# A change to a kernel

A Trainium2 kernel in Tile for eight cores. Each change is traced through the code before it is run; then its result is given, and at the end why.

## The reference

~~~python
import numpy as np
import jax
import jax.numpy as jnp
def _softmax(x, axis=-1):
    return jax.nn.softmax(x, axis=axis)
def _gelu(x):
    return jax.nn.gelu(x, approximate=True)
def _silu(x):
    return jax.nn.silu(x)
def _sigmoid(x):
    return jax.nn.sigmoid(x)
def _layernorm(x, axis=-1, eps=1e-05):
    m = jnp.mean(x, axis=axis, keepdims=True)
    v = jnp.var(x, axis=axis, keepdims=True)
    return (x - m) / jnp.sqrt(v + eps)
def _scatter_add(tgt, idx, src, axis=0):
    return tgt.at[idx].add(src)
def _segment_sum(src, seg, n):
    return jax.ops.segment_sum(src, seg, n)
kernel_name = 'mk_macaron_d1_jaxref_r8_b718cc'
def setup_float32(seed: int=0):
    np.random.seed(seed)
    _w = jnp.asarray
    def _L0_attn_setup():
        import jax, jax.numpy as jnp
        import numpy as np
        import math
        D_MODEL = 128
        N_HEADS = 16
        D_HEAD = D_MODEL // N_HEADS
        MAX_SEQ_LEN = 256
        BASE = 10000.0
        def _rope_tables(L):
            pos = jnp.arange(L, dtype=jnp.float32)[:, None]
            freqs = jnp.exp(-math.log(BASE) * jnp.arange(0, D_HEAD, 2, dtype=jnp.float32) / D_HEAD)
            angles = pos * freqs
            return (jnp.sin(angles), jnp.cos(angles))
        def _apply_rope(x, sin, cos):
            s = sin[None, :, None, :]
            c = cos[None, :, None, :]
            x_even, x_odd = (x[..., ::2], x[..., 1::2])
            rot_even = x_even * c - x_odd * s
            rot_odd = x_even * s + x_odd * c
            return jnp.stack([rot_even, rot_odd], axis=-1).reshape(x.shape)
        key = jax.random.key(0)
        k0, k1, k2, k3, k4 = jax.random.split(key, 5)
        B, L = (2, 256)
        scale = 1.0 / math.sqrt(D_MODEL)
        return {'x': jax.random.normal(k0, (B, L, D_MODEL), dtype=jnp.float32), 'W_q': jax.random.normal(k1, (D_MODEL, D_MODEL), dtype=jnp.float32) * scale, 'W_k': jax.random.normal(k2, (D_MODEL, D_MODEL), dtype=jnp.float32) * scale, 'W_v': jax.random.normal(k3, (D_MODEL, D_MODEL), dtype=jnp.float32) * scale, 'W_o': jax.random.normal(k4, (D_MODEL, D_MODEL), dtype=jnp.float32) * scale}
    _L0_attn_in = _L0_attn_setup()
    def _L0_ffn_setup():
        import jax, jax.numpy as jnp
        import numpy as np
        B, S, H, F, E = (1, 256, 128, 256, 8)
        def _swiglu(x, wg, wu, wd):
            return jax.nn.silu(x @ wg.T) * (x @ wu.T) @ wd.T
        key = jax.random.key(0)
        ks = jax.random.split(key, 8)
        sc = 1.0 / np.sqrt(H)
        scf = 1.0 / np.sqrt(F)
        return {'hidden_states': jax.random.normal(ks[0], (B, S, H), jnp.float32), 'gate_w': jax.random.normal(ks[1], (E, H), jnp.float32) * sc, 'shared_gate': jax.random.normal(ks[2], (F, H), jnp.float32) * sc, 'shared_up': jax.random.normal(ks[3], (F, H), jnp.float32) * sc, 'shared_down': jax.random.normal(ks[4], (H, F), jnp.float32) * scf, 'r_gate': jax.random.normal(ks[5], (E, F, H), jnp.float32) * sc, 'r_up': jax.random.normal(ks[6], (E, F, H), jnp.float32) * sc, 'r_down': jax.random.normal(ks[7], (E, H, F), jnp.float32) * scf}
    _L0_ffn_in = _L0_ffn_setup()
    _d = {'L0_attn_x': _L0_attn_in['x'], 'L0_attn_W_q': _L0_attn_in['W_q'], 'L0_attn_W_k': _L0_attn_in['W_k'], 'L0_attn_W_v': _L0_attn_in['W_v'], 'L0_attn_W_o': _L0_attn_in['W_o'], 'L0_ffn_gate_w': _L0_ffn_in['gate_w'], 'L0_ffn_shared_gate': _L0_ffn_in['shared_gate'], 'L0_ffn_shared_up': _L0_ffn_in['shared_up'], 'L0_ffn_shared_down': _L0_ffn_in['shared_down'], 'L0_ffn_r_gate': _L0_ffn_in['r_gate'], 'L0_ffn_r_up': _L0_ffn_in['r_up'], 'L0_ffn_r_down': _L0_ffn_in['r_down']}
    _x0 = _d['L0_attn_x']
    _d['L0_attn_x'] = jax.random.normal(jax.random.fold_in(jax.random.key(0), 1), (8, 256, 128), dtype=_x0.dtype)
    del _x0
    return _d
def reference_float32(L0_attn_x, L0_attn_W_q, L0_attn_W_k, L0_attn_W_v, L0_attn_W_o, L0_ffn_gate_w, L0_ffn_shared_gate, L0_ffn_shared_up, L0_ffn_shared_down, L0_ffn_r_gate, L0_ffn_r_up, L0_ffn_r_down):
    def _L0_attn_ref(x, W_q, W_k, W_v, W_o):
        import jax, jax.numpy as jnp
        import numpy as np
        import math
        D_MODEL = 128
        N_HEADS = 16
        D_HEAD = D_MODEL // N_HEADS
        MAX_SEQ_LEN = 256
        BASE = 10000.0
        def _rope_tables(L):
            pos = jnp.arange(L, dtype=jnp.float32)[:, None]
            freqs = jnp.exp(-math.log(BASE) * jnp.arange(0, D_HEAD, 2, dtype=jnp.float32) / D_HEAD)
            angles = pos * freqs
            return (jnp.sin(angles), jnp.cos(angles))
        def _apply_rope(x, sin, cos):
            s = sin[None, :, None, :]
            c = cos[None, :, None, :]
            x_even, x_odd = (x[..., ::2], x[..., 1::2])
            rot_even = x_even * c - x_odd * s
            rot_odd = x_even * s + x_odd * c
            return jnp.stack([rot_even, rot_odd], axis=-1).reshape(x.shape)
        B, L, _ = x.shape
        sin, cos = _rope_tables(L)
        q = (x @ W_q.T).reshape(B, L, N_HEADS, D_HEAD)
        k = (x @ W_k.T).reshape(B, L, N_HEADS, D_HEAD)
        v = (x @ W_v.T).reshape(B, L, N_HEADS, D_HEAD)
        q = _apply_rope(q, sin, cos)
        k = _apply_rope(k, sin, cos)
        scores = jnp.einsum('blhd,bshd->bhls', q, k) / math.sqrt(D_HEAD)
        weights = jax.nn.softmax(scores, axis=-1)
        out = jnp.einsum('bhls,bshd->blhd', weights, v).reshape(B, L, D_MODEL)
        return out @ W_o.T
    def _L0_ffn_ref(hidden_states, gate_w, shared_gate, shared_up, shared_down, r_gate, r_up, r_down):
        import jax, jax.numpy as jnp
        import numpy as np
        B, S, H, F, E = (1, 256, 128, 256, 8)
        def _swiglu(x, wg, wu, wd):
            return jax.nn.silu(x @ wg.T) * (x @ wu.T) @ wd.T
        b, s, h = hidden_states.shape
        x = hidden_states.reshape(-1, h)
        shared_out = _swiglu(x, shared_gate, shared_up, shared_down)
        logits = x @ gate_w.T
        top_id = jnp.argmax(logits, axis=-1)
        score = jax.nn.sigmoid(jnp.max(logits, axis=-1))
        xs = x * score[:, None]
        def body(acc, ws):
            wg, wu, wd, e = ws
            xe = jnp.where((top_id == e)[:, None], xs, 0.0)
            return (acc + _swiglu(xe, wg, wu, wd), None)
        acc0 = jnp.zeros_like(x)
        routed_out, _ = jax.lax.scan(body, acc0, (r_gate, r_up, r_down, jnp.arange(E)))
        return (shared_out + routed_out).reshape(b, s, h)
    x = L0_attn_x
    x = x + 0.5 * _L0_ffn_ref(_layernorm(x, axis=-1), L0_ffn_gate_w, L0_ffn_shared_gate, L0_ffn_shared_up, L0_ffn_shared_down, L0_ffn_r_gate, L0_ffn_r_up, L0_ffn_r_down)
    x = x + _L0_attn_ref(_layernorm(x, axis=-1), L0_attn_W_q, L0_attn_W_k, L0_attn_W_v, L0_attn_W_o)
    x = x + 0.5 * _L0_ffn_ref(_layernorm(x, axis=-1), L0_ffn_gate_w, L0_ffn_shared_gate, L0_ffn_shared_up, L0_ffn_shared_down, L0_ffn_r_gate, L0_ffn_r_up, L0_ffn_r_down)
    return x
_drawn_inputs = setup_float32
def setup_float32(seed=0):
    import zlib
    import numpy as np
    out = dict(_drawn_inputs(seed))
    spreads = {}
    factors = {}
    for name, (base, spread) in spreads.items():
        noise = np.random.default_rng([zlib.crc32(name.encode()), seed]).standard_normal(out[name].shape)
        drawn = base * np.exp(spread * noise) if base else spread * noise
        out[name] = jnp.asarray(drawn.astype(out[name].dtype))
    for name, factor in factors.items():
        out[name] = (out[name] * factor).astype(out[name].dtype)
    return out
def setup_inputs():
    return {k: jnp.asarray(v).astype(jnp.bfloat16) for k, v in setup_float32(0).items()}
def reference(**inputs):
    out = reference_float32(**{k: v.astype(jnp.float32) for k, v in inputs.items()})
    return jax.tree.map(lambda v: v.astype(jnp.bfloat16), out)
~~~

## The kernel

This version passes the check below.

~~~python
import math
import numpy as np
import concourse.bass as bass
from concourse import mybir
from concourse.libnrt import ArmIdentity
from concourse.kernels.custom_comms.operand import get_peer_info
A = mybir.AluOpType
F = mybir.ActivationFunctionType
X = mybir.AxisListType.X
BF = mybir.dt.bfloat16
F16 = mybir.dt.float16
F32 = mybir.dt.float32
U32 = mybir.dt.uint32
H = 128
NE = 8
EPS = 1e-5
CAP = 64
NS = NE * CAP
SAFE = (70.0 * 8.0**0.5) ** 2
GROUPS = [list(range(8))]
ET = mybir.EngineType
def input_shard_spec():
    return {"L0_attn_x": (("core_a", "core_b", "hbm"), None, None)}
def _tables():
    import ml_dtypes
    d = np.arange(H) % 8
    freq = np.exp(-math.log(10000.0) * (2.0 * (d // 2)) / 8.0)
    col = np.arange(256)
    pos = 2 * (col % 128) + col // 128
    ang = freq[:, None] * pos[None, :]
    c = np.cos(ang)
    s = np.sin(ang) * np.where(d % 2 == 0, -1.0, 1.0)[:, None]
    sc = 8.0**-0.25
    cs = np.stack([c * sc, c * sc, s * sc, s * sc], axis=1).reshape(H, 4 * 256)
    i = np.arange(H)
    jm = np.stack([i % 32 // 8 == j for j in range(4)], axis=1)
    jm = np.where(jm, SAFE, -1.0)
    slots = np.tile(CAP * np.arange(NE), (H, 2))
    experts = np.tile(np.arange(NE), (H, 1))
    id1 = np.concatenate([np.eye(H), jm, experts, slots], axis=1)
    swap = np.eye(H)[i ^ 1]
    block = i[:, None] // 8 == i[None, :] // 8
    before = i[:, None] < i[None, :]
    id2 = np.concatenate([before, block, swap], axis=1)
    return [t.astype(ml_dtypes.bfloat16) for t in (id1, id2, cs)]
class Ctx:
    pass
def kernel(tc, ins, outs):
    nc = tc.nc
    V, S, P, T = nc.vector, nc.scalar, nc.gpsimd, nc.tensor
    out = outs[0]
    id1_np, id2_np, cs_np = _tables()
    id1_d = nc.inline_tensor(id1_np, name="mk_const_id1")
    id2_d = nc.inline_tensor(id2_np, name="mk_const_id2")
    cb_d = nc.inline_tensor(cs_np, name="mk_const_cs")
    with (
        tc.sbuf_pool(name="w", bufs=1) as wp,
        tc.sbuf_pool(name="f1", bufs=1) as sp1,
        tc.sbuf_pool(name="at", bufs=1) as sp2,
        tc.sbuf_pool(name="f3", bufs=1) as sp3,
    ):
        pools = (sp1, sp2, sp3)
        k = Ctx()
        def wt(name, shape, dt=BF):
            return wp.tile(shape, dt, name=name)
        k.x = wt("x", [128, 2, H])
        id1 = wt("id1", [128, 156])
        id2 = wt("id2", [128, 384])
        cb = wt("cb", [128, 1024])
        cf = wt("cf", [128, 12], F32)
        gw = wt("gw", [8, H])
        sgn = wt("sgn", [128, 2, 128])
        sun = wt("sun", [128, 2, 128])
        sdn = wt("sdn", [128, 256])
        wn = wt("wn", [128, 4, 128])
        sgT = wt("sgT", [128, 1, 256])
        suT = wt("suT", [128, 1, 256])
        sdT = wt("sdT", [128, 2, 128])
        rgT = wt("rgT", [128, 1, 2048])
        ruT = wt("ruT", [128, 1, 2048])
        rdT = wt("rdT", [128, 2, 1024])
        wT = wt("wT", [128, 4, 128])
        xin = ins["L0_attn_x"][:, :, :].rearrange("b t h -> (b t) h")
        nc.sync.dma_start(out=k.x[:], in_=xin.rearrange("(p j) h -> p j h", j=2))
        def tr(t, ap, eng=nc.sync):
            eng.dma_start_transpose(out=t[:], in_=ap)
        nc.scalar.dma_start(out=id1[:], in_=id1_d[:, :])
        P.dma_start(out=gw[:], in_=ins["L0_ffn_gate_w"][:, :])
        nc.scalar.dma_start(out=sgn[:], in_=ins["L0_ffn_shared_gate"][:, :].rearrange("(p f) h -> p f h", f=2))
        nc.sync.dma_start(out=sun[:], in_=ins["L0_ffn_shared_up"][:, :].rearrange("(p f) h -> p f h", f=2))
        P.dma_start(out=id2[:], in_=id2_d[:, :])
        nc.sync.dma_start(out=sdn[:], in_=ins["L0_ffn_shared_down"][:, :])
        tr(ruT, ins["L0_ffn_r_up"][:, :, :].rearrange("e f h -> (e f) h"))
        tr(rgT, ins["L0_ffn_r_gate"][:, :, :].rearrange("e f h -> (e f) h"))
        tr(rdT, ins["L0_ffn_r_down"][:, :, :].rearrange("e h f -> (e h) f"))
        for i, w in enumerate("qkvo"):
            nc.sync.dma_start(out=wn[:, i], in_=ins["L0_attn_W_" + w][:, :])
        nc.sync.dma_start(out=cb[:], in_=cb_d[:, :])
        ident = id1[:, 0:128]
        slot0 = id1[:, 140:156]
        before = id2[:, 0:128]
        block = id2[:, 128:256]
        swap = id2[:, 256:384]
        ctab = cb[:, 0:512].rearrange("p (a t) -> p a t", a=2)
        stab = cb[:, 512:1024].rearrange("p (a t) -> p a t", a=2)
        limit = cf[:, 0:4]
        experts = cf[:, 4:12]
        mh = wt("mh", [128, 2], F32)
        V.memset(mh[:], -0.5)
        mhalf = mh[:]
        wqT, wkT, wvT, woT = (wT[:, i] for i in range(4))
        every = wt("every", [128, 8, 256])
        junk = wt("junk", [128, 512])
        V.memset(junk[:], 0.0)
        preload = wt("preload", [128, 1], F32)
        S.activation(preload[:], junk[:, 0:1], F.Silu)
        ones = wt("ones", [128, 128])
        V.memset(ones[:], 1.0)
        vaug = wt("vaug", [128, 2, 16, 9])
        V.memset(vaug[:], 1.0)
        iota = wt("iota", [128, NS], F16)
        P.iota(iota[:], pattern=[[1, NS]], base=0, channel_multiplier=0, allow_small_or_imprecise_dtypes=True)
        gwT = wt("gwT", [128, 8])
        nsg = wt("nsg", [128, 8], F32)
        gwc = wt("gwc", [8, 128], F32)
        gws = wt("gws", [8, 1], F32)
        gwn = wt("gwn", [8, 2, 128])
        gwT2 = wt("gwT2", [128, 2, 8])
        wog = wt("wog", [128, 2, 8])
        wsw = wt("wsw", [128, 2, 128])
        m8b = wt("m8b", [128, 2, 8], F32)
        lgs = wt("lgs", [128, 2, 8], F32)
        ixb_ = wt("ixb_", [128, 2, 8], U32)
        def warm(dst, n, cols=512):
            for _ in range(n):
                T.matmul(dst[:, 0:cols], lhsT=junk[:, 0:128], rhs=junk[:, 0:cols], start=True, stop=True, skip_group_check=True)
        def stats(sp, xt, n):
            st = sp.tile([128, 2, 6], F32, name=f"st{n}")
            mv = sp.tile([128, 2, 2], F32, name=f"mv{n}")
            rs = sp.tile([128, 2], F32, name=f"rs{n}")
            ve = sp.tile([128, 2], F32, name=f"ve{n}")
            for j in range(2):
                V.bn_stats(st[:, j], xt[:, j])
            for j in range(2):
                V.bn_aggr(mv[:, j], st[:, j])
            V.tensor_scalar(ve[:], mv[:, :, 1], EPS, None, A.add)
            P.tensor_tensor(rs[:], ve[:], mhalf, A.pow)
            return mv, rs
        def pick(lg, m8, ix):
            for j in range(2):
                V.max(m8[:, j], lg[:, j])
            for j in range(2):
                V.max_index(ix[:, j], m8[:, j], lg[:, j])
        def ffn(xt, n, out_dt, lgin=None):
            first = n == 1
            sp = pools[n - 1]
            with tc.psum_pool(name=f"fp{n}", bufs=1, reuse_waits="tile") as pp:
                def ps(name, tag, shape, dt=F32):
                    bufs = {"misc": 1, "gu": 4}.get(tag, 1)
                    return pp.tile(shape, dt, name=f"{name}{n}", tag=tag, bufs=bufs)
                def sb(name, shape, dt=BF):
                    return sp.tile(shape, dt, name=f"{name}{n}")
                accf = ps("warm", "acc", [128, 512])[:]
                if first:
                    m8, ix = sb("m8", [128, 2, 8], F32), sb("ix", [128, 2, 8], U32)
                    warm(accf, 5)
                    px = ps("px", "gu", [128, 2, 128], BF)
                    xT = sb("xT", [128, 2, 128])
                    for j in range(2):
                        T.transpose(px[:, j], xt[:, j], ident)
                    S.copy(xT[:], px[:])
                    pg = ps("pg", "misc", [128, 8], BF)
                    T.transpose(pg[:], gw[:], ident[0:8, 0:8])
                    warm(accf, 1)
                else:
                    m8, ix = m8b, ixb_
                mv, rs = stats(sp, xt, n)
                y = sb("y", [128, 2, H])
                for j in range(2):
                    P.tensor_scalar(y[:, j], xt[:, j], mv[:, j, 0:1], rs[:, j : j + 1], A.subtract, A.mult)
                if not first:
                    pick(lgin, m8, ix)
                if first:
                    V.tensor_copy(cf[:], id1[:, 128:140])
                    V.tensor_copy(gwT[:], pg[:])
                    center_gate()
                    lg = ps("lg", "gu", [128, 3, 8])
                    for j in range(2):
                        T.matmul(lg[:, j], lhsT=xT[:, j], rhs=gwT[:], start=True, stop=True)
                    T.matmul(lg[:, 2], lhsT=ones[:], rhs=gwT[:], start=True, stop=True)
                    p1 = ps("p1", "gu", [128, 6, 128], BF)
                    for f in range(2):
                        T.transpose(p1[:, f], sgn[:, f], ident)
                        T.transpose(p1[:, 2 + f], sun[:, f], ident)
                        T.transpose(p1[:, 4 + f], sdn[:].rearrange("p (c f) -> p f c", f=2)[:, f], ident)
                    warm(accf, 1)
                    S.copy(sgT[:, 0], p1[:, 0:2].rearrange("p a b -> p (a b)"))
                    S.copy(suT[:, 0], p1[:, 2:4].rearrange("p a b -> p (a b)"))
                    S.copy(sdT[:], p1[:, 4:6])
                    L = sb("L", [128, 2, 8], F32)
                    V.tensor_scalar(nsg[:], lg[:, 2], -1.0, None, A.mult)
                    for j in range(2):
                        V.scalar_tensor_tensor(L[:, j], nsg[:], mv[:, j, 0:1], lg[:, j], A.mult, A.add)
                    pick(L, m8, ix)
                oh = sb("oh", [128, 2, 8])
                sel = sb("sel", [128, 2, 8], F32)
                slot = sb("slot", [128, 2], F32)
                flag = sb("flag", [1, 1], mybir.dt.int32)
                z = sb("z", [128, 2], F32)
                th = sb("th", [128, 2], F32)
                rss = sb("rss", [128, 2], F32)
                D = sb("D", [128, 2, NS])
                ys = sb("ys", [128, 2, H])
                V.tensor_tensor(
                    oh[:], experts[:, None, :].broadcast_to([128, 2, 8]), ix[:, :, 0:1].broadcast_to([128, 2, 8]), A.is_equal
                )
                pos = ps("pos", "misc", [128, 3, 8])
                ohf = oh[:].rearrange("p j e -> p (j e)")
                posf = pos[:, 0:2].rearrange("p j e -> p (j e)")
                T.matmul(posf, lhsT=ident, rhs=slot0, start=True, stop=False, skip_group_check=True)
                T.matmul(posf, lhsT=before, rhs=ohf, start=False, stop=False, skip_group_check=True)
                T.matmul(pos[:, 1], lhsT=ones[:], rhs=oh[:, 0], start=False, stop=True, skip_group_check=True)
                for j in range(2):
                    T.matmul(pos[:, 2], lhsT=ones[:], rhs=oh[:, j], start=False, stop=(j == 1), skip_group_check=True)
                V.tensor_tensor(z[:], m8[:, :, 0], rs[:], A.mult)
                S.activation(th[:], z[:], F.Tanh, scale=0.5)
                warm(accf, 2 if first else 3)
                V.tensor_tensor(sel[:], oh[:], pos[:, 0:2], A.mult)
                V.tensor_reduce(flag[:], pos[0:1, 2], X, A.max)
                V.tensor_reduce(slot[:], sel[:], X, A.add)
                V.scalar_tensor_tensor(rss[:], th[:], 1.0, rs[:], A.add, A.mult)
                keep = sb("keep", [128, 1], F32)
                P.memset(keep[:], 1.0)
                dT = ps("dT", "acc", [128, 2, 4, 128], BF)
                Dt = sb("Dt", [128, 2, 4, 128])
                nb = sb("nb", [128, 1], F32)
                def flip(j):
                    for r in range(4):
                        T.transpose(dT[:, j, r], D[:, j, r * 128 : r * 128 + 128], ident)
                V.tensor_scalar(D[:, 0], iota[:], slot[:, 0:1], None, A.is_equal)
                V.scalar_tensor_tensor(nb[:], mv[:, 1, 0:1], -1.0, rss[:, 1:2], A.mult, A.mult)
                V.tensor_scalar(D[:, 1], iota[:], slot[:, 1:2], None, A.is_equal)
                V.tensor_scalar(ys[:, 0], xt[:, 0], mv[:, 0, 0:1], rss[:, 0:1], A.subtract, A.mult)
                S.activation(ys[:, 1], xt[:, 1], F.Identity, bias=nb[:], scale=rss[:, 1:2])
                rv = nc.values_load(flag[:], min_val=0, max_val=256)
                with tc.If(rv > CAP):
                    routed_exact(sb, ps, xt, ix, ys, keep)
                for j in range(2):
                    flip(j)
                pT = ps("pT", "misc", [128, 2, 128], BF)
                yT = sb("yT", [128, 2, 128])
                V.tensor_scalar(
                    Dt[:].rearrange("p a b c -> p (a b c)"), dT[:].rearrange("p a b c -> p (a b c)"), keep[:], None, A.mult
                )
                yTf = yT[:].rearrange("p j t -> p (j t)")
                xe = sb("xe", [128, NS])
                hf = NS // 2
                for q in range(2):
                    pe = ps(f"pe{q}", ("gs", "us")[q], [128, hf])
                    c = slice(q * hf, q * hf + hf)
                    for j in range(2):
                        T.matmul(pe[:], lhsT=ys[:, j], rhs=D[:, j, c], start=(j == 0), stop=(j == 1))
                    S.activation(xe[:, c], pe[:], F.Copy, scale=0.5)
                for j in range(2):
                    T.transpose(pT[:, j], y[:, j], ident)
                V.tensor_copy(yT[:], pT[:])
                ss = sb("ss", [128, 2, 256])
                hs = sb("hs", [128, 2, 256])
                h = sb("h", [128, 2, 2, hf])
                sg = sb("sg", [128, 2, 2, hf])
                ob = sb("ob", [128, 4, 128])
                def expand(t, w, q, f):
                    for i in range(4):
                        e = q * 4 + i
                        c = e * 256 + f * 128
                        T.matmul(
                            t[:, i * CAP : i * CAP + CAP], lhsT=w[:, 0, c : c + 128], rhs=xe[:, e * CAP : e * CAP + CAP],
                            start=True, stop=True,
                        )
                gs = ps("gs", "gs", [128, 2, 256])
                us = ps("us", "us", [128, 2, 256])
                def shared(t, w):
                    for f in range(2):
                        T.matmul(t[:, f], lhsT=w[:, 0, f * 128 : f * 128 + 128], rhs=yTf, start=True, stop=True)
                for q in range(2):
                    for f in range(2):
                        tags = ("acc", "misc") if (q, f) == (1, 0) else ("gu", "gu")
                        g = ps("g", tags[0], [128, hf])
                        u = ps("u", tags[1], [128, hf])
                        expand(g, rgT, q, f)
                        S.activation(sg[:, q, f], g[:], F.Silu)
                        expand(u, ruT, q, f)
                        V.tensor_tensor(h[:, q, f], sg[:, q, f], u[:], A.mult)
                        if (q, f) == (0, 1):
                            shared(gs, sgT)
                        elif (q, f) == (1, 1):
                            shared(us, suT)
                S.activation(ss[:], gs[:], F.Silu)
                for j in range(2):
                    c = slice(j * 128, j * 128 + 128)
                    V.tensor_tensor(hs[:, :, c], ss[:, :, c], us[:, :, c], A.mult)
                acc = [ps("acc0", "acc", [128, 128]), ps("acc1", "gs", [128, 128])]
                o = [ps(f"o{q}", "gu", [128, 2, 128]) for q in range(2)]
                def down(t, q, f):
                    for i in range(4):
                        e = q * 4 + i
                        b = (e % 2) * CAP
                        T.matmul(
                            t[b : b + CAP, i // 2], lhsT=h[:, q, f, i * CAP : i * CAP + CAP],
                            rhs=rdT[:, f, e * 128 : e * 128 + 128], start=(f == 0 and i < 2), stop=(f == 1),
                            tile_position=(0, b), skip_group_check=True,
                        )
                def scatter(j, q):
                    for r in range(2 * q, 2 * q + 2):
                        T.matmul(acc[j][:], lhsT=Dt[:, j, r], rhs=ob[:, r], start=(r == 0), stop=(r == 3))
                for q in range(2):
                    for f in range(2):
                        down(o[q], q, f)
                    S.copy(ob[:, 2 * q : 2 * q + 2], o[q][:])
                for j in range(2):
                    scatter(j, 0)
                for j in range(2):
                    for fs in range(2):
                        T.matmul(acc[j][:], lhsT=hs[:, fs, j * 128 : j * 128 + 128], rhs=sdT[:, fs], start=False, stop=False)
                for j in range(2):
                    scatter(j, 1)
                if first:
                    prep_late(ps)
                xo = wt(f"xo{n}", [128, 2, H], out_dt)
                for j in range(2):
                    V.scalar_tensor_tensor(xo[:, j], acc[j][:], 0.5, xt[:, j], A.mult, A.add)
            return xo
        def routed_exact(sb, ps, xt, ix, ys, keep):
            idf = sb("idf", [128, 2], F32)
            dg = sb("dg", [128, 2, 128])
            ixs = sb("ixs", [128, 256])
            yst = sb("yst", [128, 256])
            M = sb("M", [128, 256])
            xm = sb("xm", [128, 256])
            sg = sb("sgx", [128, 256])
            h = sb("hx", [128, 2, 256])
            V.memset(keep[:], 0.0)
            V.tensor_copy(idf[:], ix[:, :, 0])
            pt = ps("xt", "misc", [128, 2, 128], BF)
            pi = ps("xi", "gu", [128, 2, 128])
            gu = ps("xg", "gu", [128, 2, 256])
            for j in range(2):
                V.tensor_scalar(dg[:, j], ident, idf[:, j : j + 1], None, A.mult)
                T.transpose(pt[:, j], ys[:, j], ident)
                T.matmul(pi[:, j], lhsT=ones[:], rhs=dg[:, j], start=True, stop=True)
            V.tensor_scalar(yst[:], pt[:].rearrange("p j t -> p (j t)"), 0.5, None, A.mult)
            V.tensor_copy(ixs[:], pi[:].rearrange("p j t -> p (j t)"))
            with tc.For_i(0, NE) as e:
                V.tensor_scalar(M[:], ixs[:], experts[:, bass.ds(e, 1)], None, A.is_equal)
                V.tensor_tensor(xm[:], yst[:], M[:], A.mult)
                for f in range(2):
                    c = bass.ds(e * 256 + f * 128, 128)
                    T.matmul(gu[:, 0], lhsT=rgT[:, 0, c], rhs=xm[:], start=True, stop=True)
                    T.matmul(gu[:, 1], lhsT=ruT[:, 0, c], rhs=xm[:], start=True, stop=True)
                    S.activation(sg[:], gu[:, 0], F.Silu)
                    V.tensor_tensor(h[:, f], sg[:], gu[:, 1], A.mult)
                for j in range(2):
                    for f in range(2):
                        T.matmul(
                            pi[:, j], lhsT=h[:, f, j * 128 : j * 128 + 128], rhs=rdT[:, f, bass.ds(e * 128, 128)],
                            start=(f == 0), stop=(f == 1),
                        )
                    V.scalar_tensor_tensor(xt[:, j], pi[:, j], 0.5, xt[:, j], A.mult, A.add)
        late = {}
        def prep_late(ps):
            p2 = ps("p2", "gu", [128, 4, 128], BF)
            p3 = ps("p3", "gu", [128, 2, 128])
            pg = ps("pg2", "misc", [128, 2, 8], BF)
            for i in range(2):
                T.transpose(pg[:, i], gwn[:, i], ident[0:8, 0:8])
            S.copy(gwT2[:], pg[:])
            for i in range(4):
                T.transpose(p2[:, i], wn[:, i], ident)
            for i in range(2):
                T.matmul(p3[:, i], lhsT=wn[:, i], rhs=swap, start=True, stop=True)
            S.activation(preload[:], ones[:, 0:1], F.Exp)
            S.copy(wT[:], p2[:])
            S.copy(wsw[:], p3[:])
        def center_gate():
            V.tensor_reduce(gws[:], gw[:], X, A.add)
            P.tensor_scalar(gws[:], gws[:], 1.0 / H, None, A.mult)
            P.tensor_tensor(gwc[:], gw[:], gws[:].broadcast_to([8, 128]), A.subtract)
            P.tensor_copy(gwn[:, 0], gwc[:])
            P.tensor_tensor(gwn[:, 1], gwc[:], gwn[:, 0], A.subtract)
        def attn(xt):
            n = 2
            sp = pools[1]
            with tc.psum_pool(name="ap", bufs=1, reuse_waits="tile") as pp:
                def sb(name, shape, dt=BF):
                    return sp.tile(shape, dt, name=f"a_{name}")
                def ps(name, tag, shape, dt=F32):
                    return pp.tile(shape, dt, name=f"p_{name}", tag=tag, bufs={"s": 3, "m": 2}[tag])
                t1, t2, q, sq = (sb(nm, [128, 2, 256]) for nm in ("t1", "t2", "q", "sq"))
                km = sb("km", [128, 4, 256])
                E = sb("E", [128, 4, 4, 2, 256])
                a = sb("a", [128, 2, H])
                mv, rs = stats(sp, xt, n)
                P.memset(every[:], 0.0)
                junkp = ps("junk", "s", [128, 512])[:]
                pw = ps("wog", "m", [128, 8])
                for i in range(2):
                    T.matmul(pw[:], lhsT=wn[:, 3], rhs=gwT2[:, i], start=(i == 0), stop=(i == 1))
                warm(junkp, 6)
                xc = sb("xc", [128, 2, H])
                dg = sb("dg", [128, 2, 128])
                yT = sb("yT", [128, 2, 128])
                for j in range(2):
                    V.tensor_scalar(xc[:, j], xt[:, j], mv[:, j, 0:1], None, A.subtract)
                V.tensor_copy(wog[:, 0], pw[:])
                V.tensor_tensor(wog[:, 1], pw[:], wog[:, 0], A.subtract)
                for j in range(2):
                    V.tensor_scalar(dg[:, j], ident, rs[:, j : j + 1], None, A.mult)
                py = ps("yT", "m", [128, 2, 128])
                for j in range(2):
                    T.matmul(py[:, j], lhsT=xc[:, j], rhs=dg[:, j], start=True, stop=True)
                warm(junkp, 2)
                S.copy(yT[:], py[:])
                yTf = yT[:].rearrange("p j t -> p (j t)")
                pa, pb = [None] * 2, [None] * 2
                for i, plain in ((1, wkT), (0, wqT)):
                    pb[i] = ps(f"pb{i}", "s", [128, 256])
                    T.matmul(pb[i][:], lhsT=wsw[:, i], rhs=yTf, start=True, stop=True)
                    pa[i] = ps(f"pa{i}", "s" if i else "m", [128, 256])
                    T.matmul(pa[i][:], lhsT=plain, rhs=yTf, start=True, stop=True)
                def rope1(i):
                    V.tensor_tensor(t1[:, i], ctab[:, i], pa[i][:], A.mult)
                def rope2(i):
                    V.tensor_tensor(t2[:, i], stab[:, i], pb[i][:], A.mult)
                def rope(i):
                    V.tensor_tensor(q[:, i], t1[:, i], t2[:, i], A.add)
                n2 = ps("n2", "m", [128, 2, 256])
                nm2 = sb("nm2", [128, 2], F32)
                jg = sb("jg", [128, 4], F32)
                for i in (1, 0):
                    S.activation(sq[:, i], pa[i][:], F.Square)
                    T.matmul(n2[:, i], lhsT=block, rhs=sq[:, i], start=True, stop=True)
                rope2(1)
                rope2(0)
                rope1(1)
                P.tensor_tensor(q[:, 1], t1[:, 1], t2[:, 1], A.add)
                rope1(0)
                V.tensor_reduce(nm2[:], n2[:], X, A.max)
                def keys(j):
                    V.tensor_scalar(km[:, j], q[:, 1], jg[:, j : j + 1], None, A.mult)
                rope(0)
                V.scalar_tensor_tensor(
                    jg[:], nm2[:, 0:1].broadcast_to([128, 4]), nm2[:, 1:2], limit, A.mult, A.is_le
                )
                keys(0)
                pv = ps("pv", "m", [128, 2, 128])
                for j in range(2):
                    T.matmul(pv[:, j], lhsT=yT[:, j], rhs=wvT, start=True, stop=True)
                for j in range(1, 4):
                    keys(j)
                V.tensor_copy(vaug[:, :, :, 0:8], pv[:].rearrange("p j (h d) -> p j h d", d=8))
                safe = sb("safe", [128, 1])
                o = ps("o", "m", [128, 2, 16, 9])
                begun = [True]
                def scores(j, gp):
                    st = ps("st", "s", [128, 2, 2, 256])
                    for i in range(2):
                        for gg in range(2):
                            r = 32 * (2 * gp + gg)
                            T.matmul(
                                st[:, gg, i], lhsT=km[r : r + 32, j, i * 128 : i * 128 + 128],
                                rhs=q[r : r + 32, 0], start=True, stop=True, tile_position=(r, 0),
                            )
                    if (j, gp) == (3, 1):
                        for gg in range(2):
                            S.activation(E[:, j, 2 * gp + gg], st[:, gg], F.Exp)
                    else:
                        S.activation(E[:, j, 2 * gp : 2 * gp + 2], st[:], F.Exp)
                def values(j, gp):
                    for gg in range(2):
                        g = 2 * gp + gg
                        for lt in range(2):
                            for i in range(2):
                                T.matmul(
                                    o[:, lt, 4 * g + j], lhsT=E[:, j, g, i, lt * 128 : lt * 128 + 128],
                                    rhs=vaug[:, i, 4 * g + j], start=begun[0], stop=(i == 1), skip_group_check=True,
                                )
                                begun[0] = False
                units = [(j, gp) for j in range(4) for gp in range(2)]
                for u in range(2):
                    scores(*units[u])
                hi = sb("xhi", [128, 2, 128])
                lo = sb("xlo", [128, 2, 128])
                xT = sb("xT", [128, 4, 128])
                flag = sb("flag", [1, 1], mybir.dt.int32)
                for u in range(8):
                    if u + 2 < 8:
                        scores(*units[u + 2])
                    if u == 0:
                        V.tensor_copy(hi[:], xt[:])
                        V.tensor_tensor(lo[:], xt[:], hi[:], A.subtract)
                    if u == 2:
                        V.tensor_scalar(safe[:], nm2[:, 0:1], nm2[:, 1:2], SAFE, A.mult, A.is_le)
                    if u == 4:
                        pf = ps("flag", "m", [1, 1])
                        T.matmul(pf[:], lhsT=safe[:], rhs=ones[:, 0:1], start=True, stop=True)
                        V.tensor_scalar(flag[:], pf[:], 128.0, None, A.subtract)
                    if u == 3:
                        px = ps("px", "m", [128, 4, 128], BF)
                        for j in range(2):
                            T.transpose(px[:, j], hi[:, j], ident)
                            T.transpose(px[:, 2 + j], lo[:, j], ident)
                        V.tensor_copy(xT[:], px[:])
                    values(*units[u])
                lg = ps("lg", "m", [128, 2, 8])
                lgf = [True]
                def lmm(j, lhsT, rhs, stop=False):
                    T.matmul(lg[:, j], lhsT=lhsT, rhs=rhs, start=lgf[0], stop=stop, skip_group_check=True)
                    lgf[0] = False
                for j in range(2):
                    lmm(j, xT[:, j], gwT2[:, 0])
                    lmm(j, xT[:, j], gwT2[:, 1])
                    lmm(j, xT[:, 2 + j], gwT2[:, 0])
                junkp = ps("warm", "s", [128, 512])[:]
                warm(junkp, 5, 256)
                ri = sb("ri", [128, 2, 16], F32)
                V.reciprocal(ri[:], o[:, :, :, 8])
                V.tensor_tensor(
                    a[:].rearrange("p j (h d) -> p j h d", d=8), o[:, :, :, 0:8],
                    ri[:, :, :, None].broadcast_to([128, 2, 16, 8]), A.mult,
                )
                rv = nc.values_load(flag[:], min_val=-128, max_val=0)
                with tc.If(rv < 0):
                    exact(sb, ps, q, a)
                S.activation(preload[:], junk[:, 0:1], F.Silu)
                junkp = ps("warm2", "s", [128, 512])[:]
                po2 = ps("wo", "s", [128, 2, 512])
                po = [po2[:, j, 0:128] for j in range(2)]
                aT = sb("aT", [128, 2, 128])
                for j in range(2):
                    pT = ps(f"aT{j}", ("s", "m")[j], [128, 128], BF)
                    T.transpose(pT[:], a[:, j], ident)
                    if j:
                        S.copy(aT[:, j], pT[:])
                    else:
                        V.tensor_copy(aT[:, j], pT[:])
                warm(junkp, 1)
                for j in range(2):
                    T.matmul(po[j], lhsT=aT[:, j], rhs=woT, start=True, stop=True)
                for j in range(2):
                    lmm(j, aT[:, j], wog[:, 0])
                    lmm(j, aT[:, j], wog[:, 1], True)
                warm(junkp, 4)
                xo = wt("x2", [128, 2, H], F32)
                for j in range(2):
                    V.tensor_tensor(xo[:, j], xt[:, j], po[j], A.add)
                S.copy(lgs[:], lg[:])
            return xo
        def exact(sb, ps, q, a):
            kh = sb("xkh", [128, 256])
            o = sb("xo", [128, 2, 16, 9], F32)
            nm = sb("xnm", [128, 1], F32)
            pr = sb("xpr", [128, 2, 128])
            prT = sb("xprT", [128, 2, 128])
            ri = sb("xri", [128, 2, 16], F32)
            with tc.For_i(0, 16) as hd:
                V.tensor_tensor(kh[:], q[:, 1], block[:, bass.ds(hd * 8, 1)].broadcast_to([128, 256]), A.mult)
                for lt in range(2):
                    st = ps("xst", "s", [128, 256])
                    T.matmul(st[:], lhsT=q[:, 0, lt * 128 : lt * 128 + 128], rhs=kh[:], start=True, stop=True)
                    V.tensor_reduce(nm[:], st[:], X, A.max, negate=True)
                    S.activation(pr[:], st[:].rearrange("p (i t) -> p i t", i=2), F.Exp, bias=nm[:])
                    pt = ps("xpt", "s", [128, 2, 128], BF)
                    for i in range(2):
                        T.transpose(pt[:, i], pr[:, i], ident)
                    V.tensor_copy(prT[:], pt[:])
                    po = ps("xpo", "s", [128, 9])
                    for i in range(2):
                        T.matmul(
                            po[:], lhsT=prT[:, i], rhs=vaug[:, i, bass.ds(hd, 1), :].rearrange("p a d -> p (a d)"),
                            start=(i == 0), stop=(i == 1),
                        )
                    V.tensor_copy(o[:, lt, bass.ds(hd, 1), :].rearrange("p a d -> p (a d)"), po[:])
            V.reciprocal(ri[:], o[:, :, :, 8])
            V.tensor_tensor(
                a[:].rearrange("p j (h d) -> p j h d", d=8), o[:, :, :, 0:8],
                ri[:, :, :, None].broadcast_to([128, 2, 16, 8]), A.mult,
            )
        with tc.manual_schedule(engines={ET.PE, ET.Activation, ET.DVE, ET.Pool}):
            x1 = ffn(k.x, 1, F32)
            x2 = attn(x1)
            x3 = ffn(x2, 3, BF, lgs)
            gate = P.nop()
        tc.hold_ready_signals(GROUPS, gate.ins)
        with tc.collective(replica_groups=GROUPS, shared_outs=[every[:]], sems=1) as cc:
            (recv,) = cc.sems
            place = {ArmIdentity(i, n=128).logical: ArmIdentity(i, n=128).pa for i in range(128)}
            for arm in tc.SwitchCoreId([ET.Pool], n=128):
                rank = arm.logical % 8
                routes = [get_peer_info(place[arm.logical - rank + r], place[arm.logical - rank]) for r in range(8)]
                cc.remote_dma(
                    every[:, rank], x3[:].rearrange("p j h -> p (j h)"), remote_sem=recv,
                    pid=routes[rank].peer_pid, routing_id=routes[rank].peer_routing_id,
                    dma_engine_mask=routes[rank].peer_dma_mask,
                )
                if rank == 0:
                    cc.wait_inc(recv, sum(bin(t.peer_dma_mask).count("1") for t in routes), acquire=[every[:]])
        nc.sync.dma_start(out=out[:, :, :].rearrange("r (p j) h -> p r (j h)", j=2), in_=every[:])
~~~

## The check

Each version is built for the chip and then run in the instruction-level simulator with its race detector on. The run must end, and the outputs must be finite and agree with the reference within bounds. A version can fail by a data race, a semaphore race, a deadlock, NaN or inf, wrong values, a read of memory that it has not written, or a refusal by the build. The simulator fills memory that was never written with NaN and refuses most reads of bytes that still belong to an earlier tile. Tile gives a tile its slot at its first write; tiles of one tag take their slots in the order in which the code first writes them, while other ready work may be reordered; a deadlock over slots is found when the kernel is built.

## Change 1, to the kernel above

~~~diff
--- before.py
+++ after.py
@@ -419,7 +419,7 @@
                 for j in range(2):
                     T.matmul(py[:, j], lhsT=xc[:, j], rhs=dg[:, j], start=True, stop=True)
                 warm(junkp, 2)
-                S.copy(yT[:], py[:])
+                S.activation(yT[:], py[:], F.Copy, scale=30.0)
                 yTf = yT[:].rearrange("p j t -> p (j t)")
                 pa, pb = [None] * 2, [None] * 2
                 for i, plain in ((1, wkT), (0, wqT)):
~~~

### Trace

1. The diff has one hunk, in `attn`. `S.copy(yT[:], py[:])` becomes `S.activation(yT[:], py[:], F.Copy, scale=30.0)`. Source `py` (PSUM tag "m", F32 [128, 2, 128]), destination `yT` (SBUF bf16 [128, 2, 128]) and engine stay the same. No tag, slot, semaphore or index changes; only the stored value does.

2. Is the operand form legal? The Trainium skill's ScalarE page gives an ACTIVATE as `out = func(scale * in + bias)`, with an immediate scale allowed. The kernel already has `S.activation(xe[:, c], pe[:], F.Copy, scale=0.5)` from PSUM to bf16 SBUF, the same shape of instruction. The same page says copy-like functions appear in every table set, so the preloaded Exp set does not matter for the result. The write has the same bytes, writer and readers, so the dependency graph is unchanged.

3. Who reads `yT`? There are three readers: `yTf` as rhs for `pb[i]` (`wsw`), `yTf` as rhs for `pa[i]` (`wkT`, `wqT`), and `lhsT=yT[:, j]` for `pv`. Before the change `py = xc.T @ dg` holds (x - mean) * rs transposed, which is the layernorm output itself. Afterwards every reader receives 30 times that output.

4. Does a later line divide by 30? On the query and key side `t1`, `t2` multiply by `ctab`, `stab`, whose factor is `sc = 8.0**-0.25`, giving 1/sqrt(8) over both. No 1/30 is present, so q and k are each 30 times larger and scores are 900 times larger. On the value side `V.tensor_copy(vaug[:, :, :, 0:8], pv[:]...)` stores 30 v, while column 8 remains 1.0 from the memset. `ri = reciprocal(o[:, :, :, 8])` therefore divides by the sum of weights alone, and the 30 in the numerator survives.

5. Can the larger scores overflow Exp? `sq` is the square of `pa`, and `n2` sums it per head. Typical unscaled values are about unit variance, so a largest per-head sum near 20 becomes about 18000. The product `nm2[0] * nm2[1]` is near 3e8, against SAFE = 4900 * 8 = 39200. Thus `jg` from `A.is_le` against `limit` is 0 for j matching as well as not matching (limit -1), and `km` is all zero for j = 0, 1, 2, 3.

6. Fast path for units (0,0), (2,0) and (3,1): `st` is 0, `E` is exp(0) = 1, and the denominator sums 256 ones. `ri` is finite, and `a` becomes the plain mean of 30 v. No inf arises there.

7. The guard: `safe` is 0 on the unsafe partitions, `pf` sums it, and `flag` = pf - 128. With every head unsafe that is -128, inside `min_val=-128, max_val=0`. `rv < 0` holds, so `exact(sb, ps, q, a)` runs.

8. Does `exact` stay finite? For hd = 0, 8 and 15, `kh` masks q[:, 1] with one column of `block`; `nm` is the negated row maximum over all 256 keys; `F.Exp` with `bias=nm[:]` is at most 1 and equals about 1 at the maximum. The ones column gives a denominator of about 1 or more. So `a` is finite, and `exact` rewrites all of it. Its tiles `st`, `pt`, `po` use tag "s" with 3 slots and each is read within its trip; the hunk does not touch them.

9. What does `exact` yield? A softmax over scores 900 times the right ones is nearly one-hot, and it averages values that are 30 times too large. Elements of `a` are of order 30, whereas the reference averages many unit-size values and comes out well below 1. `po` and then `x2 = xt + po` inherit this: the attention addend is tens instead of a fraction.

10. Might the third layer hide it? `lgs` is built from `xT` and the same `aT`, so routing follows the wrong x2. Layernorm inside `ffn` removes scale only in its branch; `xo = 0.5 * acc + xt` adds the unnormalised `xt`. If one expert exceeds 64 tokens, `routed_exact` handles up to 256, so values stay finite there. The wrong x2 reaches `x3` and `every` at full size.

11. Weighing: no new ordering, space or legality concern appears. Branch `exact` is likely entered and remains finite on the printed lines; a hazard inside it is only possible. The error on the value path, a factor of 30 that nothing cancels, is certain on every schedule. The forecast is finite outputs far from the reference.

Verdict before the run: it gives wrong values (chance of passing: 2 in 100).

### Result

The version gave wrong values.

~~~text
AssertionError: relative error 2.490306e+01 > 2e-2
assert 24.903057000898592 < 0.02
~~~

## Trying a fix

Steps 4 and 9 found this fault: `scale=30.0` in `yT` has no inverse at any reader, which explains the relative error of 24.9 against 0.02. A repair must rescale the rotary tables, the `sq` norms of step 5, and the ones column of `vaug`.

~~~diff
--- before.py
+++ after.py
@@ -31,5 +31,5 @@
     c = np.cos(ang)
     s = np.sin(ang) * np.where(d % 2 == 0, -1.0, 1.0)[:, None]
-    sc = 8.0**-0.25
+    sc = 8.0**-0.25 / 30.0
     cs = np.stack([c * sc, c * sc, s * sc, s * sc], axis=1).reshape(H, 4 * 256)
     i = np.arange(H)
@@ -118,5 +118,5 @@
         V.memset(ones[:], 1.0)
         vaug = wt("vaug", [128, 2, 16, 9])
-        V.memset(vaug[:], 1.0)
+        V.memset(vaug[:], 30.0)
         iota = wt("iota", [128, NS], F16)
         P.iota(iota[:], pattern=[[1, NS]], base=0, channel_multiplier=0, allow_small_or_imprecise_dtypes=True)
@@ -438,5 +438,5 @@
                 jg = sb("jg", [128, 4], F32)
                 for i in (1, 0):
-                    S.activation(sq[:, i], pa[i][:], F.Square)
+                    S.activation(sq[:, i], pa[i][:], F.Square, scale=1.0 / 30.0)
                     T.matmul(n2[:, i], lhsT=block, rhs=sq[:, i], start=True, stop=True)
                 rope2(1)
~~~

The tables return q and k to size, Square returns the norms that SAFE bounds, and numerator and denominator of `a` both carry 30, in `exact` too. At scores near 70 the sums stay near 2e34, inside F32. No tile, engine or order changes. The new risk is bf16 rounding of the scaled `yT` and tables, which might flip a near-tied expert in the third layer; the error should otherwise match the passing version. Chance of passing: 91 in 100.

The patched version passed the check.

The pass confirms that the rescaled readers together bring the outputs within bounds; it tests no hunk alone, does not show that `exact` ran, and the patched version was not run on a chip. The patch cures the fault, keeps `scale=30.0` and adds no order. It gives up the unscaled constants, whose bf16 rounding may differ. "must rescale the rotary tables" is too strong: a factor of 1/30 on `dg` would serve in place of all three hunks.

## Why change 1 failed

The rule is the Trainium skill's ScalarE formula, `out = func(scale * in + bias)`: the factor is stored in `yT`, and each linear reader passes it on unless a later line divides it out. A quotient is free of it only if numerator and denominator both carry it. Before the change, the plain `S.copy(yT[:], py[:])` let the tables, the norms and the ones column of `vaug` all assume a layernorm output of unit scale. A chip would be harmed too: the factor is in the arithmetic of the instruction, not in any checker rule.

The trace in hindsight. Steps 3 and 4 decided it, and both hold. Recounted: 30 * 30 = 900, 20 * 900 = 18000, 18000 squared is 3.24e8, and 4900 * 8 = 39200. The failing result settles that the comparison was reached with finite values and that no race or build refusal came first. It does not show that `exact` was taken; steps 5 and 7 rest on typical input sizes, though the value path is wrong on either branch. The patched version passes with the scale of 30 still in place, so the scaled evacuation was harmful only because its readers did not allow for it.

To carry over. When a scale is added to an evacuation that feeds Q, K and V, follow it to each reader: a softmax denominator taken from a ones column cancels no scale on the values unless that column carries it too, and a range guard may only choose another path that carries the same factor, as `exact` does here.
